# A change to a kernel

A Trainium2 kernel in raw Bass. Each change is traced through the code before it is run; then its result is given, and at the end why.

## The inputs

From the reference program:

~~~python
kernel_name = 'mk_adj_preln_d4_adj_r2_6fa247'
~~~

The reference program's inputs, by name, type and shape:

~~~text
x: float32 [128, 64, 256]
adj: bool [128, 64, 64]
L0_gnn_Wq: float32 [256, 256]
L0_gnn_bq: float32 [256]
L0_gnn_Wk: float32 [256, 256]
L0_gnn_bk: float32 [256]
L0_gnn_Wv: float32 [256, 256]
L0_gnn_bv: float32 [256]
L0_gnn_Wo: float32 [256, 256]
L0_gnn_bo: float32 [256]
L1_gnn_Wq: float32 [256, 256]
L1_gnn_Wk: float32 [256, 256]
L1_gnn_Wv: float32 [256, 256]
L1_gnn_Wo: float32 [256, 256]
L1_gnn_bo: float32 [256]
L2_gnn_W: float32 [4, 256, 256]
L2_gnn_bW: float32 [4, 256]
L2_gnn_attn: float32 [4, 256, 256]
L2_gnn_A_w: float32 [256, 1024]
L2_gnn_fc_w: float32 [256, 256]
L2_gnn_g1_w: float32 [256, 256]
L2_gnn_g2_w: float32 [256, 256]
L2_gnn_gbias: float32 [256]
L3_gnn_Wq: float32 [256, 256]
L3_gnn_Wk: float32 [256, 256]
L3_gnn_Wv: float32 [256, 256]
L3_gnn_Wo: float32 [256, 256]
L3_gnn_bo: float32 [256]
~~~

## The kernel

This version passes the check below. Parts that the changes do not touch are left out, as marked.

~~~python
from contextlib import ExitStack
import concourse.bass as bass
import numpy as np
from concourse import mybir
F32 = mybir.dt.float32
F32R = mybir.dt.float32r
BF16 = mybir.dt.bfloat16
U8 = mybir.dt.uint8
ALU = mybir.AluOpType
ACT = mybir.ActivationFunctionType
AX_X = mybir.AxisListType.X
P = 128
SQ = 64
D = 256
DC = D // P
NB = 4
TOK = NB * SQ
TT = TOK // P
H2 = 4
L2 = 3
LO = 32
RH = LO + H2
SLOTS = 2
EPS = 1e-5
MASKED = -1e30
ATT = [dict(layer=0, heads=8, mats=0, bias=1), dict(layer=1, heads=4, mats=4, bias=2),
       dict(layer=3, heads=4, mats=8, bias=3)]
M_G, M_W, M_A, M_FG, M_G2, MATS = 12, 16, 20, 24, 26, 27
R_WNAT, R_WT, R_ATT, R_AW, R_FCT, R_FCNAT, R_G1T, R_G2T, RAW = 12, 16, 20, 24, 28, 29, 30, 31, 32
C_ID, C_EYE, C_STATIC, C_ONES, C_SEL1, C_SEL2, C_SELAB, C_HALF, C_HEADS, C_RT, CST = 0, 128, 192, 384, 512, 640, 896, 898, 899, 768, 903
SPLITS = [(M_W, R_WT, 4), (0, 0, 4), (4, 4, 4), (8, 8, 4), (M_A, R_AW, 4), (M_FG, R_FCT, 1), (M_G2, R_G2T, 1)]
# ... lines 32 to 48 left out
    c[0:4, C_SEL1:C_SEL1 + P] = 0
    c[2:4, C_SEL1:C_SEL1 + P] = 1
    c[4:6, C_SEL2:C_SEL2 + P] = 1
    c[[0, 2, 4, 32], C_SELAB] = 1
    c[[1, 3, 5], C_SELAB + 1] = 1
    for part in (0, LO):
        rows = np.arange(part, part + H2)
        c[rows, C_HEADS + rows - part] = 1
        c[rows, C_RT:C_RT + P] = 1
    c[:, C_HALF] = -0.5
    return c
H_BANKS, O_BANKS, Y_BANKS = (0, 3), (2, 0), (2, 3)
E_BANKS, G_BANKS = (2, 3, 0, 1), (3, 1)
ORDER = {e: (66, (1,) * 111) for e in ("pe", "act", "dve", "pool")}
class Counts:
    def __init__(self, i, keep=lambda x: x):
        self.once = keep(i + 1)
        self.before = None if isinstance(i, int) and i == 0 else keep(i * 16)
        self.two = [keep(i * 2 + (n + 1)) for n in range(2)]
        self.four = [keep(i * 4 + (n + 1)) for n in range(4)]
        self.six = [keep(i * 6 + (n + 1)) for n in range(6)]
        self.eight = [keep(i * 8 + (n + 1)) for n in range(8)]
        self.att = [keep(i * 3 + (n + 1)) for n in range(3)]
        self.dma = keep(i * 16 + 16)
        self.dma2 = keep(i * 32 + 32)
def build(nc, x_in, adjq_in, adjt_in, mats_in, cols_in, rows_in, cst_in, out):
    GROUPS = x_in.shape[0] // TOK
    ITERS = GROUPS // SLOTS
# ... lines 77 to 81 left out
    with ctx:
        def sb(name, shape, dt, scope=ctx):
            return scope.enter_context(nc.sbuf_tensor(name, shape, dt))
        def sem(name):
            return ctx.enter_context(nc.semaphore(name))
        WHI = sb("w_hi", [P, MATS, DC, D], F32R)
        WLO = sb("w_lo", [P, MATS, DC, D], F32R)
        ROWS = sb("bias_rows", [SQ, H2 * D], F32R)
        SELR = sb("sel_rows", [P, 4, P], F32R)
        CF = sb("consts", [P, P + SQ + 1 + H2], F32)
        STATIC = sb("static_masks", [P, 3, SQ], BF16)
        COLS = sb("bias_cols", [P, 12], F32)
        CVEC = sb("c_vec", [P, DC, H2], F32)
        UVEC = sb("u_vec", [P, 2, DC, RH], F32R)
        S0 = sb("s0", [RH, 1], F32)
        IDENT = CF[:, 0:P]
        EYE = CF[:, P:P + SQ]
        HALF = CF[:, P + SQ:P + SQ + 1]
        HEADS = CF[0:RH, P + SQ + 1:P + SQ + 1 + H2]
        X, XN, HT, MASKA, MASKO, ADJ8, ADJT8, SMALL = ([] for _ in range(8))
# ... lines 102 to 110 left out
        STATS = [m[:, 0:12].rearrange("p (t c) -> p t c", t=TT) for m in SMALL]
        MV = [m[:, 12:16].rearrange("p (t c) -> p t c", t=TT) for m in SMALL]
        VE = [m[:, 16:18] for m in SMALL]
        RSTD = [m[:, 18:20] for m in SMALL]
        ROWMAX = [m[:, 20:36] for m in SMALL]
        ROWSUM = [m[:, 36:52] for m in SMALL]
        RECIP = [m[:, 52:68] for m in SMALL]
        scope = ExitStack()
        RAWM = sb("raw_mats", [P, RAW, DC, D], F32, scope)
        T1 = RAWM[:, R_WT:R_WT + H2, :, :]
        RAWR = sb("raw_rows", [SQ, H2 * D], F32, scope)
        RAWRH = HT[0][0:SQ, :, :, :].rearrange("p j c k -> p (j c k)")
        RAWC = sb("raw_consts", [P, CST], F32, scope)
        A1 = sb("attn_b", [P, DC, H2], F32, scope)
        S0M = sb("s0_matrix", [RH, H2], F32, scope)
        BPAD = sb("b_padded", [P, DC, RH], F32, scope)
        UPAD = sb("u_padded", [P, DC, RH], F32, scope)
# ... lines 128 to 142 left out
        WIDE, AT, F, RS, CT = ([] for _ in range(5))
# ... lines 144 to 150 left out
        PS = ctx.enter_context(nc.psum_tensor("ps", [P, 8, 512], F32))
        def bank(s, n):
            return PS[:, 4 * s + n, :]
        def o_view(s, c):
            return PS[:, 4 * s + O_BANKS[c]:4 * s + O_BANKS[c] + 2, 0:P].rearrange("p e (t q) -> p t e q", q=SQ)
        def e_view(s, part, oc, h):
            return WIDE[s][:, part, oc, :].rearrange("p (b h q) -> p b h q", h=H2, q=SQ)[:, :, h, :]
        def e_bank(s, b, oc):
            return bank(s, b)[:, oc * TOK:oc * TOK + TOK].rearrange("p (b q) -> p b q", q=SQ)
        def tanh_buf(s, t):
            return XN[s][:, :] if t == 0 else F[s][:, 0:512]
        ONCE = (["r_ps", "r_hi", "r_lo", "r4_ready", "hh_ready", "hl_ready",
                 "ha_sb", "x_ha", "hat_ps", "hat_hi", "hat_lo", "res2"])
        TWICE = ["diff", "gated", "s2_ps", "tanh", "at_f", "at_hi", "at_lo", "rs_ps", "rs_hi", "rs_lo", "g_ps", "gate_t", "masks"]
        FOUR = ["e_ps", "e_hi", "e_lo", "ah_ps", "ah_hi", "ah_lo", "hp_ps", "ct_hi", "ct_lo", "ha_mm"]
        NORM = ["bn", "var", "ve", "rstd", "xn_ready", "hT_ps", "hT_hi", "hT_lo"]
        ATTS = ["q_ps", "k_ps", "v_ps", "q_sb", "k_sb", "v_sb", "s_ps", "masked", "rowmax", "exp", "recip", "probs",
                 "pt_ps", "pt_sb", "o_ps", "oT_hi", "oT_lo", "y_ps", "res"]
        S = [{n: sem(f"{n}_{s}") for n in ONCE + TWICE + FOUR + NORM + ATTS + ["x_in", "adj_in", "adjT_in", "stored"]}
# ... lines 170 to 175 left out
        NORM_OF = (0, 1, 3, 2)
        def norm_count(a, v):
            return v.four[NORM_OF[a]]
        def units(a):
            first, blocks = ((0, 2), (4, 1), (6, 1))[a]
            return [(first + 2 * j + cj, 2 * j + cj, j, cj) for j in range(blocks) for cj in range(2)]
        def turned(a):
            us = units(a)
            return [us[0:2], us[2:4]] if len(us) == 4 else [us[0:1], us[1:2]]
        def norm_halves(a, v):
            return v.eight[2 * NORM_OF[a]:2 * NORM_OF[a] + 2]
        def att_steps(a):
            us = units(a)
            softmax = []
            for i in range(len(us) + 1):
                softmax += [("mask", a, u) for u in us[i:i + 1]] + [("max", a, u) for u in us[max(i - 1, 0):i]]
            return ([("bn", a, 0), ("bn", a, 1), ("stats", a, 0), ("norm", a, 0)] + [("masks", a, 0)] * (a == 0)
                    + [("turn", a, 0), ("turn", a, 1), ("q", a, 0), ("k", a, 0), ("v", a, 0)]
                    + [("scores", a, u) for u in us] + softmax + [("soft", a, u) for u in us]
                    + [("pt", a, 0), ("pt", a, 1), ("pv", a, 0), ("pv", a, 1), ("out", a, 0), ("out", a, 1)])
# ... lines 196 to 201 left out
        STEPS = att_steps(0) + att_steps(1) + L2_STEPS + att_steps(2)
# ... lines 203 to 206 left out
            def turn(first, now, before):
                done = 0
                for k in range(n):
                    step(0, STEPS[k], now)
                    for done in range(done + 1, done + merge[k] + 1):
                        if done > lag:
                            step(1, STEPS[done - lag - 1], now)
                        elif not first:
                            step(1, STEPS[n - lag + done - 1], before)
# ... lines 216 to 222 left out
        def alone(eng):
            eng.sem_inc(setup["waited"], 1)
        @block.sync
        def _(sp):
# ... lines 227 to 234 left out
            def load_x(s, g):
                sp.dma_start(X[s][:, :].rearrange("p (t d) -> p t d", t=TT), x_v[:, g, :, :]).then_inc(S[s]["x_in"], 16)
            def load_adj(s, g):
                for half in range(2):
                    sp.dma_start(ADJ8[s][SQ * half:SQ * half + SQ, :], adjq_v[:, g, :]).then_inc(S[s]["adj_in"], 16)
            def load_adjT(s, g):
                for e in range(2):
                    sp.dma_start(ADJT8[s][SQ * e:SQ * e + SQ, :, e, :], adjt_v[e, :, g, :, :]
                                 ).then_inc(S[s]["adjT_in"], 16)
# ... lines 244 to 247 left out
            def turn(s, g, gnext, now):
                if gnext is not None:
# ... lines 250 to 254 left out
                    load_adjT(s, gnext)
                sp.wait_ge(S[s]["res"], now.six[5])
                if gnext is not None:
                    alone(sp)
# ... lines 259 to 276 left out
            def step(s, what, v):
                k, a, i = what
                sm = S[s]
                if k == "stats":
                    n = norm_count(a, v)
                    pool.wait_ge(sm["ve"], n)
                    nc.gpsimd.tensor_tensor(RSTD[s], VE[s], HALF.broadcast_to([P, TT]), ALU.pow
                                            ).then_inc(sm["rstd"], 1)
                elif k == "r":
                    pool.wait_ge(sm["r_lo"], v.once)
                    nc.gpsimd.tensor_tensor(
                        R4[s][0:RH, :].rearrange("p (b h q) -> p b h q", h=H2, q=SQ),
                        RS[s][0:RH, 0:TOK].bitcast(F32).rearrange("p (b q) -> p b q", q=SQ).unsqueeze(2).broadcast_to([RH, NB, H2, SQ]),
                        HEADS.unsqueeze(1).unsqueeze(3).broadcast_to([RH, NB, H2, SQ]), ALU.mult
                        ).then_inc(sm["r4_ready"], 1)
                elif k == "hat" and i == 0:
                    pool.wait_ge(sm["ha_sb"], v.once)
                    nc.gpsimd.tensor_tensor(X[s][:, :], X[s][:, :], F[s][:, 0:512], ALU.add).then_inc(sm["x_ha"], 1)
# ... lines 295 to 297 left out
        def _(pe):
            def mm(o, lhsT, rhs, start, stop):
                return nc.tensor.matmul(o, lhsT, rhs, start=start, stop=stop, skip_group_check=True)
            def split3(o, terms, start=True, stop=True):
                n = 3 * len(terms)
                i = 0
                for lh, ll, rh, rl in terms:
                    for a, b in ((lh, rh), (lh, rl), (ll, rh)):
                        last = mm(o, a, b, start and i == 0, stop and i == n - 1)
                        i += 1
                return last
# ... lines 309 to 324 left out
            for h in range(H2):
                pe.wait_ge(setup["t1_sb"], h + 1)
                for ic in range(DC):
                    for c in range(DC):
                        last = mm(PS[:, h, ic * D:ic * D + D], RAWM[:, R_WNAT + h, c, ic * P:ic * P + P],
                                  T1[:, h, c, :], c == 0, c == DC - 1)
                last.then_inc(setup["g_ps"], 1)
            pe.wait_ge(raw_sems[5], 16)
            for ic in range(DC):
                for c in range(DC):
                    last = mm(PS[:, 5, ic * D:ic * D + D], RAWM[:, R_FCNAT, c, ic * P:ic * P + P],
                              RAWM[:, R_G1T, c, :], c == 0, c == DC - 1)
            last.then_inc(setup["g_ps"], 1)
            pe.wait_ge(setup["vec_sb"], 1)
            for h in range(H2):
# ... lines 340 to 353 left out
            pe.wait_ge(setup["vec_sb"], 3)
            pe.wait_ge(setup["rows"], 4)
            def transposed_h(s, a, c, v):
                for t in range(TT):
                    if c == 0:
                        pe.wait_ge(S[s]["xn_ready"], norm_halves(a, v)[t])
                    last = nc.tensor.transpose(bank(s, H_BANKS[c])[:, t * P:t * P + P],
                                               XN[s][:, t * D + c * P:t * D + c * P + P], IDENT)
                last.then_inc(S[s]["hT_ps"], 1)
            def features_out(s, o, m, oc, halves=None):
                for c in range(DC):
                    if halves:
                        pe.wait_ge(S[s]["hT_lo"], halves[c])
                    last = split3(o, [(WHI[:, m, c, oc * P:oc * P + P], WLO[:, m, c, oc * P:oc * P + P],
                                       HT[s][:, 0, c, :], HT[s][:, 1, c, :])], start=c == 0, stop=c == DC - 1)
                return last
            def tokens_out(o, actT, t, m, bias=None, start=True, ready=None, halves=()):
                for c in range(DC):
                    if ready is not None and t == 0:
                        pe.wait_ge(ready, halves[c])
                    last = split3(o, [(actT(0, c)[:, t * P:t * P + P], actT(1, c)[:, t * P:t * P + P],
                                       WHI[:, m, c, :], WLO[:, m, c, :])],
                                  start=start and c == 0, stop=bias is None and c == DC - 1)
                if bias is not None:
                    last = mm(o, SELR[0:SQ, 1, :], ROWS[:, bias * D:bias * D + D], False, True)
                return last
            def att(s, k, a, i, v):
                sm, L, n = S[s], ATT[a], v.att[a]
                hd = D // L["heads"]
                two = L["heads"] == 8
                if k == "turn":
                    transposed_h(s, a, i, v)
                elif k in ("q", "k"):
                    b = 1 if k == "q" else 2
                    for oc in range(DC):
# ... lines 389 to 413 left out
                elif k == "pt":
                    for u, _, j, cj in turned(a)[i]:
                        pe.wait_ge(sm["probs"], v.eight[u])
                        for at in range(cj * TOK, cj * TOK + TOK, P):
                            last = nc.tensor.transpose(bank(s, 1 - i)[:, at:at + P], PR[s][:, j, at:at + P], IDENT)
                    last.then_inc(sm["pt_ps"], 1)
                elif k == "pv":
                    if i == 0:
                        pe.wait_ge(sm["v_sb"], n)
                    pe.wait_ge(sm["pt_sb"], v.six[2 * a + (1 if two else i)])
                    alone(pe)
                    for h in range(i * L["heads"] // 2, (i + 1) * L["heads"] // 2):
                        r, half, blocks = h * hd % P, h % 2, 2 if two else 1
                        j, cj = h // 2 % blocks, h // 2 // blocks
                        for t in range(TT):
                            for e in range(2):
                                at = cj * 256 + t * P + half * SQ
                                last = mm(bank(s, O_BANKS[i] + e)[r:r + hd, t * SQ:t * SQ + SQ],
                                          V[s][SQ * e:SQ * e + SQ, t, h * hd:h * hd + hd],
                                          PTS[s][SQ * e:SQ * e + SQ, j, at:at + SQ], True, True)
                    last.then_inc(sm["o_ps"], 1)
                elif k == "out":
                    tokens_out(bank(s, Y_BANKS[i])[:, 0:D], lambda j, c: OT[s][:, j, c, :], i, L["mats"] + 3,
                               L["bias"], ready=sm["oT_lo"], halves=v.six[2 * a:]).then_inc(sm["y_ps"], 1)
            def l2(s, k, i, v):
                sm, n = S[s], v.once
                wide = lambda j, c: WIDE[s][:, j, c, :]
                ct = lambda h: (CT[s][:, 0, :], CT[s][:, 1, :]) if h % 2 == 0 else (AT[s][:, 0, 0, :], AT[s][:, 1, 0, :])
                if k == "turn":
                    transposed_h(s, L2, i, v)
                elif k == "r":
                    for c in range(DC):
                        pe.wait_ge(sm["hT_lo"], norm_halves(L2, v)[c])
                        last = split3(bank(s, 1)[0:RH, 0:TOK], [(UVEC[:, 0, c, :], UVEC[:, 1, c, :],
                                                                 HT[s][:, 0, c, :], HT[s][:, 1, c, :])],
                                      start=c == 0, stop=c == DC - 1)
                    last.then_inc(sm["r_ps"], 1)
                elif k == "e":
                    if i == H2 - 1:
                        pe.wait_ge(sm["r_lo"], n)
                    for oc in range(DC):
                        last = features_out(s, bank(s, E_BANKS[i])[:, oc * TOK:oc * TOK + TOK], M_G + i, oc)
                    last.then_inc(sm["e_ps"], 1)
                elif k == "s2":
                    o = bank(s, 2 + i)
                    for c in range(DC):
                        if i == 0:
                            pe.wait_ge(sm["e_lo"], v.eight[6 + c])
                        split3(o, [(HT[s][:, 0, c, i * P:i * P + P], HT[s][:, 1, c, i * P:i * P + P],
                                    wide(0, c)[:, i * 512:i * 512 + 512], wide(1, c)[:, i * 512:i * 512 + 512])],
                               start=c == 0, stop=False)
                    if i == 0:
                        pe.wait_ge(sm["r4_ready"], n)
                    mm(o, SELR[0:RH, 3, :], R4[s][0:RH, i * 512:i * 512 + 512], False, True
                       ).then_inc(sm["s2_ps"], 1)
                elif k == "a":
                    pe.wait_ge(sm["at_lo"], v.two[i])
                    for j in range(2):
                        last = mm(bank(s, i), SELR[:, 0, :], AT[s][:, j, i, :], j == 0, j == 1)
                    last.then_inc(sm["rs_ps"], 1)
                elif k == "ah":
                    for c in range(DC):
                        if i:
                            pe.wait_ge(sm["rs_lo"], v.two[c])
                        at = i * D + c * P
                        split3(bank(s, 2 * (1 - i) + c), [(CT[s][:, 0, at:at + P], CT[s][:, 1, at:at + P],
                                                           AT[s][:, 0, i, :], AT[s][:, 1, i, :])]
                               ).then_inc(sm["ah_ps"], 1)
                elif k == "hp":
                    part = lambda x: x.rearrange("p (b h q) -> p b h q", h=H2, q=SQ)[:, :, i, :]
                    for oc in range(DC):
                        o = bank(s, i % 2)[:, oc * TOK:oc * TOK + TOK]
                        for c in range(DC):
                            if i == 0 and oc == 0:
                                pe.wait_ge(sm["ah_lo"], v.four[2 + c])
                            split3(o, [(WHI[:, M_W + i, c, oc * P:oc * P + P], WLO[:, M_W + i, c, oc * P:oc * P + P],
                                        part(wide(0, c)), part(wide(1, c)))], start=c == 0, stop=False)
                        last = mm(o, ROWS[:, i * D + oc * P:i * D + oc * P + P], part(RS[s][:, :]), False, True)
                    last.then_inc(sm["hp_ps"], 1)
                elif k == "ha":
                    pe.wait_ge(sm["ct_lo"], v.four[i])
                    hi, lo = ct(i)
                    for t in range(TT):
                        for c in range(DC):
                            at = c * TOK + t * P
                            m = M_A + i
                            for j, (x, w) in enumerate(((hi, WHI), (hi, WLO), (lo, WHI))):
                                last = mm(bank(s, 2)[:, t * D:t * D + D], x[:, at:at + P], w[:, m, c, :],
                                          i == 0 and t == 0 and c == 0 and j == 0,
                                          i == H2 - 1 and t == TT - 1 and c == DC - 1 and j == 2)
                    last.then_inc(sm["ha_mm"], 1)
                elif k == "hf":
                    o = bank(s, G_BANKS[i])
                    split3(o, [(HT[s][:, 0, c, i * P:i * P + P], HT[s][:, 1, c, i * P:i * P + P],
                                WHI[:, M_FG:M_FG + 2, c, :], WLO[:, M_FG:M_FG + 2, c, :]) for c in range(DC)],
                           stop=False)
                    mm(o[:, D:2 * D], SELR[0:SQ, 2, :], ROWS[:, 0:D], False, False)
                elif k == "hat":
                    if i == 0:
                        pe.wait_ge(sm["ha_sb"], n)
                    for t in range(TT):
                        last = nc.tensor.transpose(bank(s, 2 * i)[:, t * P:t * P + P],
                                                   F[s][:, t * D + i * P:t * D + i * P + P], IDENT)
                    last.then_inc(sm["hat_ps"], 1)
                elif k == "g":
                    tokens_out(bank(s, G_BANKS[i])[:, D:2 * D], lambda j, c: CT[s][:, j, c * TOK:c * TOK + TOK], i,
                               M_G2, start=False, ready=sm["hat_lo"], halves=v.two).then_inc(sm["g_ps"], 1)
            def step(s, what, v):
                k, a, i = what
                if a == L2:
                    l2(s, k, i, v)
                else:
                    att(s, k, a, i, v)
            passes(pe, step, ORDER["pe"])
        @block.scalar
        def _(act):
            fn = nc.scalar.activation
            act.wait_ge(cst_ready, 48)
            fn(CF[:, 0:P + SQ], RAWC[:, C_ID:C_ID + P + SQ], ACT.Copy)
            fn(CF[:, P + SQ:P + SQ + 1 + H2], RAWC[:, C_HALF:C_HALF + 1 + H2], ACT.Copy).then_inc(setup["consts"], 1)
            fn(STATIC[:, :, :], RAWC[:, C_STATIC:C_STATIC + 3 * SQ], ACT.Copy)
            fn(SELR[:, :, :], RAWC[:, C_ONES:C_ONES + 4 * P], ACT.Copy).then_inc(setup["consts"], 1)
            fn(RAWRH[:, :], RAWR[:, :], ACT.Copy).then_inc(setup["rows"], 1)
            def split_hi(first, last):
                for m, r, k in SPLITS[first:last]:
                    act.wait_ge(raw_sems[max(r // 4 - 2, 0)], 48 if r < R_WNAT else 16)
                    fn(WHI[:, m:m + k, :, :], RAWM[:, r:r + k, :, :], ACT.Copy).then_inc(setup["w_hi"], 1)
            split_hi(0, 1)
            act.wait_ge(setup["w_lo"], 1)
            for h in range(H2):
                act.wait_ge(setup["t1_ps"], h + 1)
                fn(T1[:, h, :, :], PS[:, h, :], ACT.Copy).then_inc(setup["t1_sb"], 1)
            split_hi(1, 4)
            for n in range(H2 + 1):
                act.wait_ge(setup["g_ps"], n + 1)
                m, b = (M_G + n, n) if n < H2 else (M_FG + 1, 5)
                fn(WHI[:, m, :, :], PS[:, b, :], ACT.Copy).then_inc(setup["g_hi"], 1)
            split_hi(4, len(SPLITS))
            def h_hi(s, c, halves):
                act.wait_ge(S[s]["hT_ps"], halves[c])
                fn(HT[s][:, 0, c, :], bank(s, H_BANKS[c])[:, 0:TOK], ACT.Relu).then_inc(S[s]["hT_hi"], 1)
            def att(s, k, a, i, v):
                sm, n = S[s], v.att[a]
# ... lines 557 to 567 left out
                elif k == "v":
                    act.wait_ge(sm["v_ps"], n)
                    fn(V[s][:, :, :], bank(s, 3), ACT.Copy).then_inc(sm["v_sb"], 1)
                elif k == "max":
                    u, m, j, cj = i
                    act.wait_ge(sm["rowmax"], v.eight[u])
                    for b in range(NB):
                        at, row = (cj * NB + b) * SQ, m * NB + b
# ... lines 576 to 578 left out
                elif k == "pt":
                    act.wait_ge(sm["pt_ps"], v.six[2 * a + i])
                    us = turned(a)[i]
                    _, _, j, cj = us[0]
                    at = slice(cj * TOK, (cj + len(us)) * TOK)
                    fn(PTS[s][:, j, at], bank(s, 1 - i)[:, at], ACT.Copy).then_inc(sm["pt_sb"], 1)
                elif k == "pv":
                    act.wait_ge(sm["o_ps"], v.six[2 * a + i])
                    fn(OT[s][:, 0, i, :].rearrange("p (t e q) -> p t e q", t=TT, e=2), o_view(s, i), ACT.Copy
                       ).then_inc(sm["oT_hi"], 1)
            def l2(s, k, i, v):
                sm, n = S[s], v.once
                if k == "turn":
                    h_hi(s, i, norm_halves(L2, v))
                elif k == "h":
                    fn(CT[s][:, 0, :], XN[s][:, :], ACT.Relu).then_inc(sm["hh_ready"], 1)
                elif k == "r":
                    act.wait_ge(sm["r_ps"], n)
                    fn(RS[s][0:RH, 0:TOK], bank(s, 1)[0:RH, 0:TOK], ACT.Identity, bias=S0[:, :]
                       ).then_inc(sm["r_hi"], 1)
                elif k == "e":
                    act.wait_ge(sm["e_ps"], v.four[i])
                    for oc in range(DC):
                        last = fn(e_view(s, 0, oc, i), e_bank(s, E_BANKS[i], oc), ACT.Identity,
                                  bias=CVEC[:, oc, i:i + 1])
                    last.then_inc(sm["e_hi"], 1)
                elif k == "s2":
                    if i == 0:
                        act.wait_ge(sm["hl_ready"], n)
                    act.wait_ge(sm["s2_ps"], v.two[i])
                    fn(tanh_buf(s, i), bank(s, 2 + i), ACT.Tanh).then_inc(sm["tanh"], 1)
                elif k == "a":
                    act.wait_ge(sm["at_f"], v.two[i])
                    fn(AT[s][:, 0, i, :], tanh_buf(s, i), ACT.Copy).then_inc(sm["at_hi"], 1)
                    act.wait_ge(sm["rs_ps"], v.two[i])
                    fn(RS[s][:, i * 512:i * 512 + 512], bank(s, i)[0:SQ, :], ACT.Copy).then_inc(sm["rs_hi"], 1)
                elif k == "ah":
                    for c in range(DC):
                        act.wait_ge(sm["ah_ps"], v.four[2 * i + c])
                        fn(WIDE[s][:, 0, c, i * 512:i * 512 + 512], bank(s, 2 * (1 - i) + c), ACT.Copy
                           ).then_inc(sm["ah_hi"], 1)
                elif k == "hp":
                    act.wait_ge(sm["hp_ps"], v.four[i])
                    if i >= 2:
                        act.wait_ge(sm["ha_mm"], v.four[i - 2])
                    fn(CT[s][:, 0, :] if i % 2 == 0 else AT[s][:, 0, 0, :], bank(s, i % 2), ACT.Relu
                       ).then_inc(sm["ct_hi"], 1)
                elif k == "ha" and i == H2 - 1:
                    act.wait_ge(sm["ha_mm"], v.four[i])
                    fn(F[s][:, 0:512], bank(s, 2), ACT.Copy).then_inc(sm["ha_sb"], 1)
                elif k == "hat":
                    act.wait_ge(sm["hat_ps"], v.two[i])
                    at = slice(i * TOK, i * TOK + TOK)
                    fn(CT[s][:, 0, at], bank(s, 2 * i)[:, 0:TOK], ACT.Copy).then_inc(sm["hat_hi"], 1)
                elif k == "g":
                    act.wait_ge(sm["g_ps"], v.two[i])
                    fn(XN[s][:, i * D:i * D + D], bank(s, G_BANKS[i])[:, D:2 * D], ACT.Tanh, scale=0.5
                       ).then_inc(sm["gate_t"], 1)
            def step(s, what, v):
                k, a, i = what
                if a == L2:
                    l2(s, k, i, v)
                else:
                    att(s, k, a, i, v)
            passes(act, step, ORDER["act"])
        @block.vector
        def _(dve):
            tt, ts, stt = nc.vector.tensor_tensor, nc.vector.tensor_scalar, nc.vector.scalar_tensor_tensor
            def lo_part(o, full, hi):
                return tt(o, full, hi.bitcast(F32), ALU.subtract)
            dve.wait_ge(setup["rows"], 1)
            tt(RAWR[:, :], RAWR[:, :], RAWRH[:, :].bitcast(F32), ALU.subtract).then_inc(setup["rows"], 1)
            dve.wait_ge(setup["rows"], 2)
            ts(RAWR[:, :], RAWR[:, :], RAWC[0:SQ, C_SELAB + 1:C_SELAB + 2], None, ALU.mult).then_inc(setup["rows"], 1)
            dve.wait_ge(setup["rows"], 3)
            stt(ROWS[:, :], RAWRH[:, :].bitcast(F32), RAWC[0:SQ, C_SELAB:C_SELAB + 1], RAWR[:, :], ALU.mult, ALU.add
                ).then_inc(setup["rows"], 1)
            def split_lo(first, last):
                for n in range(first, last):
                    m, r, k = SPLITS[n]
                    dve.wait_ge(setup["w_hi"], n + 1)
                    lo_part(WLO[:, m:m + k, :, :], RAWM[:, r:r + k, :, :], WHI[:, m:m + k, :, :]
                            ).then_inc(setup["w_lo"], 1)
# ... lines 662 to 681 left out
            dve.wait_ge(setup["u"], 2)
            nc.vector.tensor_copy(UVEC[:, 0, :, :], UPAD[:, :, :]).then_inc(setup["u"], 1)
            dve.wait_ge(setup["u"], 3)
            lo_part(UVEC[:, 1, :, :], UPAD[:, :, :], UVEC[:, 0, :, :])
            tt(S0M[:, :], PS[0:RH, 4, 0:H2], HEADS, ALU.mult).then_inc(setup["vec_sb"], 1)
            dve.wait_ge(setup["vec_sb"], 2)
            nc.vector.reduce_sum(S0[:, :], S0M[:, :], AX_X).then_inc(setup["vec_sb"], 1)
            dve.wait_ge(setup["vec_sb"], 3)
            def x_ready(s, a, t, v):
                sm = S[s]
                if a == L2:
                    dve.wait_ge(sm["res"], v.six[2 + t])
                elif a == 0:
                    dve.wait_ge(sm["x_in"], v.dma)
                elif a == 1:
                    dve.wait_ge(sm["res"], v.six[t])
                else:
                    dve.wait_ge(sm["res2"], v.once)
            def bn(s, a, t, v):
                x_ready(s, a, t, v)
                nc.vector.bn_stats(STATS[s][:, t, :], X[s][:, t * D:t * D + D]).then_inc(S[s]["bn"], 1)
            def stats(s, a, v):
                sm, n = S[s], norm_count(a, v)
                dve.wait_ge(sm["bn"], norm_halves(a, v)[1])
                alone(dve)
                for t in range(TT):
                    last = nc.vector.bn_aggr(MV[s][:, t, :], STATS[s][:, t, :])
                last.then_inc(sm["var"], 1)
                dve.wait_ge(sm["var"], n)
                ts(VE[s], MV[s][:, :, 1], EPS, None, ALU.add).then_inc(sm["ve"], 1)
            def norm(s, a, v, before):
                if a == 0 and before is not None:
                    dve.wait_ge(S[s]["stored"], before)
                dve.wait_ge(S[s]["rstd"], norm_count(a, v))
                for t in range(TT):
                    ts(XN[s][:, t * D:t * D + D], X[s][:, t * D:t * D + D], MV[s][:, t, 0:1],
                       RSTD[s][:, t:t + 1], ALU.subtract, ALU.mult).then_inc(S[s]["xn_ready"], 1)
            def masks(s, v):
                sm = S[s]
                dve.wait_ge(sm["adj_in"], v.dma2)
                ts(MASKA[s][:, :], ADJ8[s][:, :], -1.0, -MASKED, ALU.add, ALU.mult).then_inc(sm["masks"], 1)
                dve.wait_ge(sm["masks"], v.two[0])
                tt(MASKO[s][:, :].rearrange("p (b k) -> p b k", b=NB), MASKA[s][:, :].rearrange("p (b k) -> p b k", b=NB),
                   EYE.unsqueeze(1).broadcast_to([P, NB, SQ]), ALU.max).then_inc(sm["masks"], 1)
            def h_lo(s, c, halves):
                dve.wait_ge(S[s]["hT_hi"], halves[c])
                stt(HT[s][:, 1, c, :], bank(s, H_BANKS[c])[:, 0:TOK], 0.0,
                    HT[s][:, 0, c, :].bitcast(F32), ALU.max, ALU.subtract).then_inc(S[s]["hT_lo"], 1)
            def att(s, k, a, i, v):
                sm, L, n = S[s], ATT[a], v.att[a]
# ... lines 732 to 754 left out
                elif k == "mask":
                    u, m, j, cj = i
                    at = slice(cj * TOK, cj * TOK + TOK)
                    dve.wait_ge(sm["s_ps"], v.eight[u])
                    if two and m == 3:
                        dve.wait_ge(sm["masks"], v.two[1])
                        mask = rows(MASKO[s][:, :])
                    elif two:
# ... lines 763 to 767 left out
                elif k == "max":
                    u, m, j, cj = i
                    dve.wait_ge(sm["masked"], v.eight[u])
                    nc.vector.reduce_max(ROWMAX[s][:, m * NB:m * NB + NB], rows(PR[s][:, j, cj * TOK:cj * TOK + TOK]),
                                         AX_X, negate=True).then_inc(sm["rowmax"], 1)
                elif k == "soft":
                    u, m, j, cj = i
                    p = rows(PR[s][:, j, cj * TOK:cj * TOK + TOK])
                    recip = RECIP[s][:, m * NB:m * NB + NB]
                    dve.wait_ge(sm["exp"], v.eight[u])
                    nc.vector.reciprocal(recip, ROWSUM[s][:, m * NB:m * NB + NB]).then_inc(sm["recip"], 1)
                    dve.wait_ge(sm["recip"], v.eight[u])
                    tt(p, p, recip.unsqueeze(2).broadcast_to([P, NB, SQ]), ALU.mult).then_inc(sm["probs"], 1)
                elif k == "pv":
                    dve.wait_ge(sm["oT_hi"], v.six[2 * a + i])
                    order = lambda x: x.rearrange("p (t e q) -> p t e q", t=TT, e=2)
                    lo_part(order(OT[s][:, 1, i, :]), o_view(s, i), order(OT[s][:, 0, i, :])).then_inc(sm["oT_lo"], 1)
                elif k == "out":
                    at = slice(i * D, i * D + D)
                    dve.wait_ge(sm["y_ps"], v.six[2 * a + i])
                    tt((XN if a == 2 else X)[s][:, at], bank(s, Y_BANKS[i])[:, 0:D], X[s][:, at], ALU.add
                       ).then_inc(sm["res"], 1)
            def l2(s, k, i, v):
                sm, n = S[s], v.once
                if k == "bn":
                    bn(s, L2, i, v)
                elif k == "stats":
                    stats(s, L2, v)
                elif k == "norm":
                    norm(s, L2, v, None)
                elif k == "turn":
                    h_lo(s, i, norm_halves(L2, v))
                elif k == "h":
                    dve.wait_ge(sm["hh_ready"], n)
                    stt(CT[s][:, 1, :], XN[s][:, :], 0.0, CT[s][:, 0, :].bitcast(F32), ALU.max, ALU.subtract
                        ).then_inc(sm["hl_ready"], 1)
                elif k == "r":
                    dve.wait_ge(sm["r_hi"], n)
                    stt(RS[s][LO:RH, 0:TOK], bank(s, 1)[LO:RH, 0:TOK], S0[LO:RH, :],
                        RS[s][LO:RH, 0:TOK].bitcast(F32), ALU.add, ALU.subtract).then_inc(sm["r_lo"], 1)
                elif k == "e":
                    dve.wait_ge(sm["e_hi"], v.four[i])
                    for oc in range(DC):
                        stt(e_view(s, 1, oc, i), e_bank(s, E_BANKS[i], oc), CVEC[:, oc, i:i + 1],
                            e_view(s, 0, oc, i).bitcast(F32), ALU.add, ALU.subtract).then_inc(sm["e_lo"], 1)
                elif k == "s2":
                    if i == 0:
                        dve.wait_ge(sm["adjT_in"], v.dma2)
                    dve.wait_ge(sm["tanh"], v.two[i])
                    seen = ADJT8[s][:, i, :, :].unsqueeze(2).broadcast_to([P, 2, H2, SQ])
                    view = tanh_buf(s, i).rearrange("p (e h q) -> p e h q", e=2, h=H2)
                    tt(view, view, seen, ALU.mult).then_inc(sm["at_f"], 1)
                elif k == "a":
                    dve.wait_ge(sm["at_hi"], v.two[i])
                    lo_part(AT[s][:, 1, i, :], tanh_buf(s, i), AT[s][:, 0, i, :]).then_inc(sm["at_lo"], 1)
                    dve.wait_ge(sm["rs_hi"], v.two[i])
                    at = slice(i * 512, i * 512 + 512)
                    lo_part(RS[s][32:SQ, at], bank(s, i)[32:SQ, :], RS[s][32:SQ, at]).then_inc(sm["rs_lo"], 1)
                elif k == "ah":
                    at = slice(i * 512, i * 512 + 512)
                    for c in range(DC):
                        dve.wait_ge(sm["ah_hi"], v.four[2 * i + c])
                        lo_part(WIDE[s][:, 1, c, at], bank(s, 2 * (1 - i) + c), WIDE[s][:, 0, c, at]
                                ).then_inc(sm["ah_lo"], 1)
                elif k == "hp":
                    dve.wait_ge(sm["ct_hi"], v.four[i])
                    hi, lo = ((CT[s][:, 0, :], CT[s][:, 1, :]) if i % 2 == 0 else (AT[s][:, 0, 0, :], AT[s][:, 1, 0, :]))
                    stt(lo, bank(s, i % 2), 0.0, hi.bitcast(F32), ALU.max, ALU.subtract).then_inc(sm["ct_lo"], 1)
                elif k == "hat":
                    dve.wait_ge(sm["hat_hi"], v.two[i])
                    at = slice(i * TOK, i * TOK + TOK)
                    lo_part(CT[s][:, 1, at], bank(s, 2 * i)[:, 0:TOK], CT[s][:, 0, at]).then_inc(sm["hat_lo"], 1)
                elif k == "g":
                    dve.wait_ge(sm["gate_t"], v.two[i])
                    diff = F[s][:, 512 + i * D:512 + i * D + D]
                    tt(diff, bank(s, G_BANKS[i])[:, 0:D], F[s][:, i * D:i * D + D], ALU.subtract).then_inc(sm["diff"], 1)
                    dve.wait_ge(sm["diff"], v.two[i])
                    stt(diff, XN[s][:, i * D:i * D + D], 1.0, diff, ALU.add, ALU.mult).then_inc(sm["gated"], 1)
                elif k == "sum":
                    dve.wait_ge(sm["x_ha"], n)
                    dve.wait_ge(sm["gated"], v.two[1])
                    stt(X[s][:, :], F[s][:, 512:1024], 0.5, X[s][:, :], ALU.mult, ALU.add).then_inc(sm["res2"], 1)
            def step(s, what, v):
                k, a, i = what
                if a == L2:
                    l2(s, k, i, v)
                else:
                    att(s, k, a, i, v)
            passes(dve, step, ORDER["dve"])
def kernel(**inputs):
# ... lines 858 to 862 left out
    W = a["L2_gnn_W"]
# ... lines 864 to 868 left out
    cols = np.concatenate([chunks(a["L0_gnn_bq"]), chunks(a["L0_gnn_bk"]), chunks(a["L2_gnn_bW"])], axis=1)
# ... lines 870 to 881 left out
    args = [nc.dram_tensor(k, v.shape, mybir.dt.from_np(v.dtype), kind="ExternalInput").ap() for k, v in arrays.items()]
    out = nc.dram_tensor("out", (boards * SQ, D), F32, kind="ExternalOutput").ap()
# ... lines 884 to 887 left out
~~~

## The check

Each version is built for the chip and then run in the instruction-level simulator with its race detector on. The run must end, and the outputs must be finite and agree with the reference within bounds. A version can fail by a data race, a semaphore race, a deadlock, NaN or inf, wrong values, a read of memory that it has not written, or a refusal by the build. The simulator fills memory that was never written with NaN and refuses most reads of bytes that still belong to an earlier tile.

## Change 1, to the kernel above

~~~diff
--- before.py
+++ after.py
@@ -58,7 +58,7 @@
     c[:, C_HALF] = -0.5
     return c
 H_BANKS, O_BANKS, Y_BANKS = (0, 3), (2, 0), (2, 3)
-E_BANKS, G_BANKS = (2, 3, 0, 1), (3, 1)
+E_BANKS, HEAD_BANKS, G_BANKS, HAT_BANKS = (2, 3, 0, 1), (3, 1), (0, 1), (3, 2)
 ORDER = {e: (66, (1,) * 111) for e in ("pe", "act", "dve", "pool")}
 class Counts:
     def __init__(self, i, keep=lambda x: x):
@@ -363,17 +363,25 @@
             def features_out(s, o, m, oc, halves=None):
                 for c in range(DC):
                     if halves:
+                        pe.wait_ge(S[s]["hT_hi"], halves[c])
+                    mm(o, WHI[:, m, c, oc * P:oc * P + P], HT[s][:, 0, c, :], c == 0, False)
+                    mm(o, WLO[:, m, c, oc * P:oc * P + P], HT[s][:, 0, c, :], False, False)
+                for c in range(DC):
+                    if halves:
                         pe.wait_ge(S[s]["hT_lo"], halves[c])
-                    last = split3(o, [(WHI[:, m, c, oc * P:oc * P + P], WLO[:, m, c, oc * P:oc * P + P],
-                                       HT[s][:, 0, c, :], HT[s][:, 1, c, :])], start=c == 0, stop=c == DC - 1)
+                    last = mm(o, WHI[:, m, c, oc * P:oc * P + P], HT[s][:, 1, c, :], False, c == DC - 1)
                 return last
-            def tokens_out(o, actT, t, m, bias=None, start=True, ready=None, halves=()):
+            def tokens_out(o, actT, t, m, bias=None, start=True, ready=(), halves=()):
+                at = slice(t * P, t * P + P)
                 for c in range(DC):
-                    if ready is not None and t == 0:
-                        pe.wait_ge(ready, halves[c])
-                    last = split3(o, [(actT(0, c)[:, t * P:t * P + P], actT(1, c)[:, t * P:t * P + P],
-                                       WHI[:, m, c, :], WLO[:, m, c, :])],
-                                  start=start and c == 0, stop=bias is None and c == DC - 1)
+                    if ready and t == 0:
+                        pe.wait_ge(ready[0], halves[c])
+                    mm(o, actT(0, c)[:, at], WHI[:, m, c, :], start and c == 0, False)
+                    mm(o, actT(0, c)[:, at], WLO[:, m, c, :], False, False)
+                for c in range(DC):
+                    if ready and t == 0:
+                        pe.wait_ge(ready[1], halves[c])
+                    last = mm(o, actT(1, c)[:, at], WHI[:, m, c, :], False, bias is None and c == DC - 1)
                 if bias is not None:
                     last = mm(o, SELR[0:SQ, 1, :], ROWS[:, bias * D:bias * D + D], False, True)
                 return last
@@ -433,8 +441,10 @@
                                           PTS[s][SQ * e:SQ * e + SQ, j, at:at + SQ], True, True)
                     last.then_inc(sm["o_ps"], 1)
                 elif k == "out":
+                    if i == 0:
+                        pe.wait_ge(sm["oT_lo"], v.six[2 * a])
                     tokens_out(bank(s, Y_BANKS[i])[:, 0:D], lambda j, c: OT[s][:, j, c, :], i, L["mats"] + 3,
-                               L["bias"], ready=sm["oT_lo"], halves=v.six[2 * a:]).then_inc(sm["y_ps"], 1)
+                               L["bias"], ready=(sm["oT_hi"], sm["oT_lo"]), halves=v.six[2 * a:]).then_inc(sm["y_ps"], 1)
             def l2(s, k, i, v):
                 sm, n = S[s], v.once
                 wide = lambda j, c: WIDE[s][:, j, c, :]
@@ -442,11 +452,14 @@
                 if k == "turn":
                     transposed_h(s, L2, i, v)
                 elif k == "r":
+                    o = bank(s, 1)[0:RH, 0:TOK]
+                    for c in range(DC):
+                        pe.wait_ge(sm["hT_hi"], norm_halves(L2, v)[c])
+                        mm(o, UVEC[:, 0, c, :], HT[s][:, 0, c, :], c == 0, False)
+                        mm(o, UVEC[:, 1, c, :], HT[s][:, 0, c, :], False, False)
                     for c in range(DC):
                         pe.wait_ge(sm["hT_lo"], norm_halves(L2, v)[c])
-                        last = split3(bank(s, 1)[0:RH, 0:TOK], [(UVEC[:, 0, c, :], UVEC[:, 1, c, :],
-                                                                 HT[s][:, 0, c, :], HT[s][:, 1, c, :])],
-                                      start=c == 0, stop=c == DC - 1)
+                        last = mm(o, UVEC[:, 0, c, :], HT[s][:, 1, c, :], False, c == DC - 1)
                     last.then_inc(sm["r_ps"], 1)
                 elif k == "e":
                     if i == H2 - 1:
@@ -456,19 +469,24 @@
                     last.then_inc(sm["e_ps"], 1)
                 elif k == "s2":
                     o = bank(s, 2 + i)
+                    keys = lambda j, c: HT[s][:, j, c, i * P:i * P + P]
+                    cols = slice(i * 512, i * 512 + 512)
+                    if i == 0:
+                        pe.wait_ge(sm["e_hi"], v.four[3])
+                    for c in range(DC):
+                        mm(o, keys(0, c), wide(0, c)[:, cols], c == 0, False)
+                        mm(o, keys(1, c), wide(0, c)[:, cols], False, False)
                     for c in range(DC):
                         if i == 0:
                             pe.wait_ge(sm["e_lo"], v.eight[6 + c])
-                        split3(o, [(HT[s][:, 0, c, i * P:i * P + P], HT[s][:, 1, c, i * P:i * P + P],
-                                    wide(0, c)[:, i * 512:i * 512 + 512], wide(1, c)[:, i * 512:i * 512 + 512])],
-                               start=c == 0, stop=False)
+                        mm(o, keys(0, c), wide(1, c)[:, cols], False, False)
                     if i == 0:
                         pe.wait_ge(sm["r4_ready"], n)
                     mm(o, SELR[0:RH, 3, :], R4[s][0:RH, i * 512:i * 512 + 512], False, True
                        ).then_inc(sm["s2_ps"], 1)
                 elif k == "a":
-                    pe.wait_ge(sm["at_lo"], v.two[i])
-                    for j in range(2):
+                    for j, part in enumerate(("at_hi", "at_lo")):
+                        pe.wait_ge(sm[part], v.two[i])
                         last = mm(bank(s, i), SELR[:, 0, :], AT[s][:, j, i, :], j == 0, j == 1)
                     last.then_inc(sm["rs_ps"], 1)
                 elif k == "ah":
@@ -481,26 +499,33 @@
                                ).then_inc(sm["ah_ps"], 1)
                 elif k == "hp":
                     part = lambda x: x.rearrange("p (b h q) -> p b h q", h=H2, q=SQ)[:, :, i, :]
+                    if i == 0:
+                        pe.wait_ge(sm["ah_lo"], v.four[1])
                     for oc in range(DC):
-                        o = bank(s, i % 2)[:, oc * TOK:oc * TOK + TOK]
+                        o = bank(s, HEAD_BANKS[i % 2])[:, oc * TOK:oc * TOK + TOK]
+                        for c in range(DC):
+                            if i == 0 and oc == 0:
+                                pe.wait_ge(sm["ah_hi"], v.four[2 + c])
+                            mm(o, WHI[:, M_W + i, c, oc * P:oc * P + P], part(wide(0, c)), c == 0, False)
+                            mm(o, WLO[:, M_W + i, c, oc * P:oc * P + P], part(wide(0, c)), False, False)
+                        mm(o, ROWS[:, i * D + oc * P:i * D + oc * P + P], part(RS[s][:, :]), False, False)
                         for c in range(DC):
                             if i == 0 and oc == 0:
                                 pe.wait_ge(sm["ah_lo"], v.four[2 + c])
-                            split3(o, [(WHI[:, M_W + i, c, oc * P:oc * P + P], WLO[:, M_W + i, c, oc * P:oc * P + P],
-                                        part(wide(0, c)), part(wide(1, c)))], start=c == 0, stop=False)
-                        last = mm(o, ROWS[:, i * D + oc * P:i * D + oc * P + P], part(RS[s][:, :]), False, True)
+                            last = mm(o, WHI[:, M_W + i, c, oc * P:oc * P + P], part(wide(1, c)), False, c == DC - 1)
                     last.then_inc(sm["hp_ps"], 1)
                 elif k == "ha":
+                    hi, lo = ct(i)
+                    tiles = [(t, c, c * TOK + t * P) for t in range(TT) for c in range(DC)]
+                    pe.wait_ge(sm["ct_hi"], v.four[i])
+                    for t, c, at in tiles:
+                        mm(bank(s, 2)[:, t * D:t * D + D], hi[:, at:at + P], WHI[:, M_A + i, c, :],
+                           i == 0 and t == 0 and c == 0, False)
+                        mm(bank(s, 2)[:, t * D:t * D + D], hi[:, at:at + P], WLO[:, M_A + i, c, :], False, False)
                     pe.wait_ge(sm["ct_lo"], v.four[i])
-                    hi, lo = ct(i)
-                    for t in range(TT):
-                        for c in range(DC):
-                            at = c * TOK + t * P
-                            m = M_A + i
-                            for j, (x, w) in enumerate(((hi, WHI), (hi, WLO), (lo, WHI))):
-                                last = mm(bank(s, 2)[:, t * D:t * D + D], x[:, at:at + P], w[:, m, c, :],
-                                          i == 0 and t == 0 and c == 0 and j == 0,
-                                          i == H2 - 1 and t == TT - 1 and c == DC - 1 and j == 2)
+                    for t, c, at in tiles:
+                        last = mm(bank(s, 2)[:, t * D:t * D + D], lo[:, at:at + P], WHI[:, M_A + i, c, :],
+                                  False, i == H2 - 1 and t == TT - 1 and c == DC - 1)
                     last.then_inc(sm["ha_mm"], 1)
                 elif k == "hf":
                     o = bank(s, G_BANKS[i])
@@ -512,12 +537,12 @@
                     if i == 0:
                         pe.wait_ge(sm["ha_sb"], n)
                     for t in range(TT):
-                        last = nc.tensor.transpose(bank(s, 2 * i)[:, t * P:t * P + P],
+                        last = nc.tensor.transpose(bank(s, HAT_BANKS[i])[:, t * P:t * P + P],
                                                    F[s][:, t * D + i * P:t * D + i * P + P], IDENT)
                     last.then_inc(sm["hat_ps"], 1)
                 elif k == "g":
                     tokens_out(bank(s, G_BANKS[i])[:, D:2 * D], lambda j, c: CT[s][:, j, c * TOK:c * TOK + TOK], i,
-                               M_G2, start=False, ready=sm["hat_lo"], halves=v.two).then_inc(sm["g_ps"], 1)
+                               M_G2, start=False, ready=(sm["hat_hi"], sm["hat_lo"]), halves=v.two).then_inc(sm["g_ps"], 1)
             def step(s, what, v):
                 k, a, i = what
                 if a == L2:
@@ -621,7 +646,7 @@
                     act.wait_ge(sm["hp_ps"], v.four[i])
                     if i >= 2:
                         act.wait_ge(sm["ha_mm"], v.four[i - 2])
-                    fn(CT[s][:, 0, :] if i % 2 == 0 else AT[s][:, 0, 0, :], bank(s, i % 2), ACT.Relu
+                    fn(CT[s][:, 0, :] if i % 2 == 0 else AT[s][:, 0, 0, :], bank(s, HEAD_BANKS[i % 2]), ACT.Relu
                        ).then_inc(sm["ct_hi"], 1)
                 elif k == "ha" and i == H2 - 1:
                     act.wait_ge(sm["ha_mm"], v.four[i])
@@ -629,7 +654,7 @@
                 elif k == "hat":
                     act.wait_ge(sm["hat_ps"], v.two[i])
                     at = slice(i * TOK, i * TOK + TOK)
-                    fn(CT[s][:, 0, at], bank(s, 2 * i)[:, 0:TOK], ACT.Copy).then_inc(sm["hat_hi"], 1)
+                    fn(CT[s][:, 0, at], bank(s, HAT_BANKS[i])[:, 0:TOK], ACT.Copy).then_inc(sm["hat_hi"], 1)
                 elif k == "g":
                     act.wait_ge(sm["g_ps"], v.two[i])
                     fn(XN[s][:, i * D:i * D + D], bank(s, G_BANKS[i])[:, D:2 * D], ACT.Tanh, scale=0.5
@@ -832,11 +857,11 @@
                 elif k == "hp":
                     dve.wait_ge(sm["ct_hi"], v.four[i])
                     hi, lo = ((CT[s][:, 0, :], CT[s][:, 1, :]) if i % 2 == 0 else (AT[s][:, 0, 0, :], AT[s][:, 1, 0, :]))
-                    stt(lo, bank(s, i % 2), 0.0, hi.bitcast(F32), ALU.max, ALU.subtract).then_inc(sm["ct_lo"], 1)
+                    stt(lo, bank(s, HEAD_BANKS[i % 2]), 0.0, hi.bitcast(F32), ALU.max, ALU.subtract).then_inc(sm["ct_lo"], 1)
                 elif k == "hat":
                     dve.wait_ge(sm["hat_hi"], v.two[i])
                     at = slice(i * TOK, i * TOK + TOK)
-                    lo_part(CT[s][:, 1, at], bank(s, 2 * i)[:, 0:TOK], CT[s][:, 0, at]).then_inc(sm["hat_lo"], 1)
+                    lo_part(CT[s][:, 1, at], bank(s, HAT_BANKS[i])[:, 0:TOK], CT[s][:, 0, at]).then_inc(sm["hat_lo"], 1)
                 elif k == "g":
                     dve.wait_ge(sm["gate_t"], v.two[i])
                     diff = F[s][:, 512 + i * D:512 + i * D + D]
~~~

### Trace

1. The hunks, in order.
 - Constants: `G_BANKS` goes from (3, 1) to (0, 1). New are `HEAD_BANKS` (3, 1) and `HAT_BANKS` (3, 2).
 - `features_out` and `tokens_out`: the hi terms come first behind a hi semaphore, the lo terms later behind the lo one.
 - "out": an added wait on `oT_lo`, and a pair of ready semaphores.
 - "r": hi terms behind `hT_hi`, lo terms behind `hT_lo`, PSUM bank 1.
 - "s2": wait `e_hi`, four matmuls, then the `e_lo` waits; banks 2 and 3.
 - "a": `at_hi`, then `at_lo`; banks 0 and 1.
 - "hp": added `ah_lo` wait, `ah_hi` waits, the bias moved inward, banks 3 and 1 instead of 0 and 1.
 - "ha": `ct_hi`, then `ct_lo`; bank 2.
 - "hat" and "g": banks (3, 2) and (0, 1).
 - ACT and DVE: the same bank renames.

2. `features_out` for q. With halves, c=0 waits `hT_hi` and issues WHI·hi and WLO·hi, c=1 likewise, then `hT_lo` gates the two WHI·lo terms. The same six products are formed. Start falls only on the first matmul and stop on the last. Are the lo halves complete for k and v? q's first output block waits for both `hT_lo` halves, and PE issues in order, so yes. The q and k step bodies are partly left out (att).

3. `tokens_out` for "out". For i=0, t=0, the new `pe.wait_ge(sm["oT_lo"], v.six[2 * a])` precedes a write to bank 2. `o_view(s, 0)` covers banks 2 and 3, and DVE's `lo_part(... o_view(s, i) ...)` increments `oT_lo` after reading them. So that write is ordered. Out 1 uses bank 3 after both `oT_lo` halves were waited for.

4. "r". It writes `bank(s, 1)[0:RH, 0:TOK]` after `hT_hi`. Is an older reader of bank 1 left? Attention 1 last used banks 0 and 1 for `o_view(s, 1)`, and its out 0 waited for the second `oT_lo`. Closed by that wait.

5. "s2", i=0. The first lines are now `pe.wait_ge(sm["e_hi"], v.four[3])` and `mm(o, keys(0, c), wide(0, c)[:, cols], c == 0, False)` with `o = bank(s, 2)`. On the first trip the wait is `e_hi` >= 4. The operands are sound: ACT wrote all four heads of WIDE's hi part by then.
 The destination is another matter. `E_BANKS` is (2, 3, 0, 1), so head 0 of "e" sits in bank 2. It has two readers. ACT reads it before its first `e_hi`. DVE reads it in `stt(e_view(s, 1, oc, i), e_bank(s, E_BANKS[i], oc), ...).then_inc(sm["e_lo"], 1)`, twice, giving `e_lo` 1 and 2.
 Does `e_hi` >= 4 show that DVE is past head 0? ACT's "e" waits only for `e_ps`, and PE's "e" waits only for `r_lo` at head 3. No ACT wait in "e" comes from DVE.

6. Could `r_lo` carry the order? PE's "e" calls `features_out` without halves, so it relies on "r" having waited for `hT_lo`, which puts "r" before "e" in the step list. DVE's "r" therefore runs before its "e", and `r_lo` says nothing of head 0. `r4_ready` and `e_lo` >= 7 are waited for only after the four matmuls have been issued. Formerly `e_lo` >= 7 stood before the first write of bank 2.

7. Could the other slot carry it? The step list has 32 + 23 + 23 attention steps, so 33 of the 111 belong to L2, at 55 to 87. With lag 66, a steady trip runs slot 1's steps 45+k beside slot 0's step k. With "e" near 62 to 66, slot 1 is then in pv (107, 108) and out (109, 110), where PE waits for `oT_lo` and might inherit DVE's order. But `elif not first:` drops those slot 1 steps in the first pass. For k up to 65 slot 0 runs alone, and slot 1's step 0 first appears after k = 66; its "bn" gives PE no wait. L2_STEPS and part of passes are left out, so the exact index of "e" is not certain, but on the first pass the printed lines offer no chain from DVE head 0 to PE's s2.
 So PE may write bank 2 while DVE still reads it. The Trainium skill's PSUM page says that TensorE writing and VectorE reading the same bank and quadrant at once is a collision and that the chip does not arbitrate. A late read would also see the overwritten values.

8. "s2", i=1. Bank 3 held head 1. PE waited for `e_lo` 8 during i=0, so this is ordered. "a" writes banks 0 and 1, which held heads 2 and 3, covered by the same wait; `AT` hi is gated by `at_hi` and lo by `at_lo`.

9. "hp". Head 0 writes bank 3, last used by ah 0, c=1. The added `ah_lo` >= 2 covers DVE's read of banks 2 and 3. The `ah_hi` waits 3 and 4 cover WIDE hi, and `ah_lo` 3 and 4 come before WIDE lo. `RS` was waited for in ah 1 through `rs_lo` 1 and 2. Head 1 in bank 1 follows `ah_lo` 4. Head 2 reuses bank 3; its readers finish by `ct_lo` 1, which "ha" 0 waits for if it precedes hp 2, as the old bank pair also required.

10. "ha" writes bank 2 after `ct_hi`. Bank 2 was ah 0, c=0, covered by `ah_lo` >= 2. Only its first matmul starts, and the other column half meets cleared bits and overwrites. CT and AT reuse still waits for `ha_mm`.

11. "hf", "hat", "g". Bank 0 was last ah 1, c=0, covered by `ah_lo` 3; hf in it is undisturbed because heads now use 3 and 1. Hat 0 takes bank 3 after ha 2 saw `ct_lo` 3, and hat 1 takes bank 2 after `ha_sb`. "g" waits for `hat_hi` and `hat_lo` before the matching CT parts. The next turn into bank 0 follows `res2`, hence `gated`. All ordered.

12. Weighing. Every other early start keeps or gains a wait for its PSUM bank: "out" and "hp" received explicit ones. "s2" received only the wait for its operands. The unordered pair is PE's s2 0 write against DVE's head 0 read, both in bank 2. The waits that follow are all satisfiable, so no deadlock is expected. The forecast is a data race on bank 2 in the first pass, with the left-out step order as the remaining doubt.

Verdict before the run: it fails with a data race (chance of passing: 13 in 100).

### Result

The version failed with a data race.

~~~text
PsumBankConflict: PSUM bank conflict (core 0): PE WRITE(ps) and the earlier DVE READ(ps) both use PSUM bank 2, partitions 0-31, and nothing orders them: the earlier instruction is DVE instruction #92 and engine PE is only synchronized with DVE instructions through #90.
Prior Instruction I-3895 : DVE TensorScalarPtr out=[dt.float32r@wide0_set+3072:[[4096, 128], [256, 4], [1, 64]]] in=[dt.float32@ps_set+1280:[[4096, 128], [1, 256]], dt.float32@c_vec_set+4:[[8, 128], [1, 1]], dt.float32@wide0_set+1024:[[4096, 128], [256, 4], [1, 64]]] op0=AluOpType.add reverse0=False op1=AluOpType.subtract reverse1=False apply_transpose=False is_tensor_scalar_addr=False is_scalar_tensor_tensor=True is_tensor_tensor_scan=False negate_second_output=False  update:S[e_lo_0]++1
Current Instruction I-666 :  PE Matmult wait:S[e_hi_0]>=4 out=[dt.float32@ps_set+1024:[[4096, 128], [1, 512]]] in=[dt.float32r@wide0_set:[[4096, 128], [1, 512]], dt.float32r@hT0_set:[[1024, 128], [1, 128]]] start_tensor_calc=True stop_tensor_calc=False tile_size=(128, 128) tile_position=(0, 0) 
~~~

## Trying a fix

Step 5 found it. DVE's read at `ps_set+1280`, with `c_vec_set+4`, is head 0, `oc` 1, in bank 2; it raises `e_lo` to 2. PE's matmul waits only for `e_hi` 4. The repair needs `e_lo` 2 before that write; the other bank reuses printed have their waits.

~~~diff
--- before.py
+++ after.py
@@ -473,4 +473,5 @@
                     cols = slice(i * 512, i * 512 + 512)
                     if i == 0:
+                        pe.wait_ge(sm["e_lo"], v.eight[1])
                         pe.wait_ge(sm["e_hi"], v.four[3])
                     for c in range(DC):
~~~

`v.eight[1]` is `e_lo` 2 on the first trip: both DVE reads of bank 2 are then done, while the lo matmuls keep their later waits, so the split stays. DVE's head 0 needs only `e_hi` 1, so no circular wait arises. Bank 3 is written after `e_lo` 8. What remains is a second conflict hidden by this one, in a step whose place in the left-out order matters, such as "hf" or "hp"; the printed waits make that unlikely. Chance of passing: 88 in 100.

The patched version passed the check.

The run confirms the missing `e_lo` order as the fault and shows that the check finds no further one behind it; the patched version was not run on a chip. The patch cures it: s2 0 gives up only its start ahead of DVE's head 0 reads, and its hi matmuls still precede the later `e_lo` waits. For "hf" and "hp", the forecast rested on a left-out step order; the pass settles that as far as the check goes.

## Why change 1 failed

The deciding rule is in the message and the Trainium skill's PSUM page: engines must be ordered per bank and quadrant. Before the change, `pe.wait_ge(sm["e_lo"], v.eight[6 + c])` ahead of the first write guarded both the lo operand and the bank. That page measures a TensorE write against a VectorE read as an error with wrong data, so a chip can return wrong values where the two accesses overlap, and also where the read comes after the write (not run).

The trace in hindsight. Steps 5 and 6 decided it, and both hold. So does the recount: 32 + 23 + 23 leaves 33 of 111, and slot 1's steps 45+k meet pv and out at k = 62 to 65.

Step 7 guessed where "e" sits, since L2_STEPS and part of passes are left out; the result settles that no other chain ordered the pair. Step 6's order of "r" before "e" was inferred too; #90 is likely the `r_lo` instruction. Step 11 never checked "hf" 1 in bank 1 against heads 1 and 3; the patched version keeps those banks and passed.

To carry over. When a matmul chain is split so that its hi terms start earlier, check the moved wait for its second duty: the lo semaphore may also have guarded the destination PSUM bank, whose last reader may be the engine that made the lo part.
